# A change to a kernel

A Trainium2 kernel in raw Bass. Each change is traced through the code before it is run; then its result is given, and at the end why.

## The inputs

From the reference program:

~~~python
kernel_name = 'mk_adaln_d2_jaxref_r8_2b6df9'
~~~

The reference program's inputs, by name, type and shape:

~~~text
L0_attn_x: float32 [2, 512, 512]
L0_attn_wq: float32 [512, 4096]
L0_attn_wk: float32 [512, 1024]
L0_attn_wv: float32 [512, 1024]
L0_attn_wo: float32 [4096, 512]
L0_ffn_W: float32 [512, 512]
L0_ffn_bias: float32 [512]
L0_ffn_A: float32 [16, 16, 512]
L0_ffn_Bf: float32 [16, 512, 16]
L0_ffn_coeffs: float32 [16]
L0_ffn_scales: float32 [16]
L0_c: float32 [2, 512]
L0_wmod: float32 [512, 3072]
L1_attn_Wq_down: float32 [512, 64]
L1_attn_Wq_up: float32 [64, 512]
L1_attn_Wq_rope: float32 [512, 8192]
L1_attn_Wkv_down: float32 [512, 64]
L1_attn_Wk_up: float32 [64, 512]
L1_attn_Wv_up: float32 [64, 512]
L1_attn_Wk_rope: float32 [512, 64]
L1_attn_Wo: float32 [512, 512]
L1_ffn_base_W: float32 [512, 512]
L1_ffn_base_b: float32 [512]
L1_ffn_router_W: float32 [15, 512]
L1_ffn_router_b: float32 [15]
L1_ffn_A: float32 [8, 16, 512]
L1_ffn_B: float32 [8, 512, 16]
L1_ffn_expert_map: int32 [15]
L1_c: float32 [2, 512]
L1_wmod: float32 [512, 3072]
~~~

## The kernel

This version passes the check below. Parts that the changes do not touch are left out, as marked.

~~~python
from contextlib import ExitStack
import concourse.bass as bass
from concourse import mybir
F32 = mybir.dt.float32
F32R = mybir.dt.float32r
I32 = mybir.dt.int32
ALU = mybir.AluOpType
ACT = mybir.ActivationFunctionType
AX = mybir.AxisListType
P = 128
B, S, D = 2, 512, 512
KT = D // P
TB = S // P
NT = B * TB
EPS = 1e-5
HQ, HKV, HD = 32, 8, 128
GQ = HQ // HKV
NPROJ = GQ + 2
TURNS = NPROJ + 1
TURN = {"K": 0, "V": 1, "Q0": 2, "Q1": 3, "Vt": 4, "Q2": 5, "Q3": 6}
MASKED = -1e30
ER0 = 256
# ... lines 23 to 32 stand in the diff
def exists(v, n):
    return not isinstance(v, int) or 0 <= v < n
def wait(eng, sem, v):
    if not isinstance(v, int) or v > 0:
        eng.wait_ge(sem, v)
def adaln_two_layers(nc, a, out):
    x_in, out_t = (v.rearrange("b (t p) d -> p (b t) d", p=P) for v in (a["L0_attn_x"], out))
    scratch = lambda name, shape: nc.dram_tensor(name, shape, F32, kind="Internal").ap()
    qc_d = scratch("qc_d", (B, H1, CR, S))
    kc_d = scratch("kc_d", (B, H1, CR, S))
    o_d = scratch("o_d", (B, H1, 2, 8, S))
    ctx = ExitStack()
    with ctx:
        def sbuf_in(stack):
            return lambda name, shape, dt=F32: stack.enter_context(nc.sbuf_tensor(name, shape, dt))
        sb = sbuf_in(ctx)
        sem = lambda name: ctx.enter_context(nc.semaphore(name))
        bank = [ctx.enter_context(nc.psum_tensor(f"bank{i}", [P, 512], F32)) for i in range(8)]
        x = sb("x", [P, NT, D])
# ... lines 52 to 64 stand in the diff
        var_eps = sb("var_eps", [P, NT])
        std = sb("std", [P, NT])
        rstd = sb("rstd", [P, NT])
        l0 = ctx.enter_context(ExitStack())
        sb0 = sbuf_in(l0)
# ... lines 70 to 157 left out
        wst = sb1("wst", [P, 2, KT, P])
# ... lines 159 to 166 left out
        l1.close()
        pre.close()
        f1 = ctx.enter_context(ExitStack())
# ... lines 170 to 187 stand in the diff
        full2 = sbh("full2", [P, 4, S])
        lg = sbh("lg", [P, NT, NR])
        lmax = sbh("lmax", [P, NT])
        lsum = sbh("lsum", [P, NT])
        lrec = sbh("lrec", [P, NT])
        prob = sbh("prob", [P, NT, NR])
        cmpg = sbh("cmpg", [P, NT, NR, NR])
# ... lines 195 to 200 stand in the diff
        lh_hi = sbh("lh_hi", [P, B * S], F32R)
# ... lines 202 to 208 stand in the diff
        la = sbh("la", [P, D])
# ... lines 210 to 217 stand in the diff
        bbias = sbh("bbias", [P, D])
        rbias = sbh("rbias", [P, NR])
        emap_i = sbh("emap_i", [16, 1], I32)
        emap = sbh("emap", [16, 1])
        ecol = sbh("ecol", [16, P])
        ehot = sbh("ehot", [16, P])
        before = sbh("before", [P, NR, NR])
        g1.close()
        NORM = [(xn0, full0, 0, 0), (xn1, full1, 0, 2), (xn1, full1, 1, 0), (xn2, full2, 1, 2)]
# ... lines 227 to 233 stand in the diff
        gate_step, gate_rows, gate_bc, gate_ready = (sem(n) for n in ("gate_step", "gate_rows", "gate_bc", "gate_ready"))
        ln_stats, ln_aggr, ln_eps, ln_std, ln_rstd, ln_norm, ln_trans, ln_full, ln_hi, ln_lo, ln_lo_odd = (
            sem(f"ln_{n}") for n in ("stats", "aggr", "eps", "std", "rstd", "norm", "trans", "full", "hi", "lo", "lo_odd"))
        kv_loaded, q_loaded, wo_loaded = sem("kv_loaded"), sem("q_loaded"), sem("wo_loaded")
        w_hi_done, w_split, wo_hi_done, wo_split = sem("w_hi_done"), sem("w_split"), sem("wo_hi_done"), sem("wo_split")
        proj_done, proj_free = sem("proj_done"), sem("proj_free")
        rope_sum, rope_hi, rope_split, v_hi_done = sem("rope_sum"), sem("rope_hi"), sem("rope_split"), sem("v_hi_done")
        scores0, rowmax0, masked0, exp0, rden0, probs0 = (sem(n) for n in ("scores0", "rowmax0", "masked0", "exp0", "rden0", "probs0"))
        trans0, pT_hi_done, pT_split, pv0 = sem("trans0"), sem("pT_hi_done"), sem("pT_split"), sem("pv0")
        oT_hi_done, oT_split, wo_mm, wo_gated, attn0_added = (sem(n) for n in ("oT_hi_done", "oT_split", "wo_mm", "wo_gated", "attn0_added"))
        f_loaded, f_cw, f_er_mm, f_er, f_as, fbias_loaded = (sem(n) for n in ("f_loaded", "f_cw", "f_er_mm", "f_er", "f_as", "fbias_loaded"))
        f_tr, f_trs, f_mg, f_hi, f_split = (sem(n) for n in ("f_tr", "f_trs", "f_mg", "f_hi", "f_split"))
        f_mm, f_bias, f_gated, f_added = (sem(n) for n in ("f_mm", "f_bias", "f_gated", "f_added"))
        pre_loaded, pre_hi, pre_split, lat_mm, lat_ready = (sem(n) for n in ("pre_loaded", "pre_hi", "pre_split", "lat_mm", "lat_ready"))
        kr_mm, kr_hi_done, kr_split, zeroed = sem("kr_mm"), sem("kr_hi_done"), sem("kr_split"), sem("zeroed")
        c_mm, c_hi_done, c_split, vc_mm, vc_ready = (sem(n) for n in ("c_mm", "c_hi_done", "c_split", "vc_mm", "vc_ready"))
        c_stored = [sem(f"c_stored{i}") for i in range(4)]
        wr_loaded = [sem(f"wr_loaded{i}") for i in range(2)]
        wr_hi_done, wr_split = sem("wr_hi_done"), sem("wr_split")
        qr_mm, q2_hi, q1_hi, q1_split = sem("qr_mm"), sem("q2_hi"), sem("q1_hi"), sem("q1_split")
        mc_loaded, k2c_loaded, m_loaded = ([sem(f"{n}{i}") for i in range(2)] for n in ("mc_loaded", "k2c_loaded", "m_loaded"))
        ones_set = sem("ones_set")
# ... lines 256 to 268 stand in the diff
        def wait_norm(eng, ph, b):
            eng.wait_ge(ln_lo, NT // 2 * ph + TB // 2 * (b + 1))
            eng.wait_ge(ln_lo_odd, NT // 2 * ph + TB // 2 * (b + 1))
# ... lines 272 to 276 left out
            return bank[4][0:2 * 32] if l == 0 else bank[2][0:2 * 32]
        USES = [(0, 1, 2, 3, 4, 5), (0, 1, 3, 4, 2, 5)]
        COLS_USED = [(2, 5), (2, 4)]
# ... lines 280 to 287 stand in the diff
        wr_v = a["L1_attn_Wq_rope"].rearrange("(k p) n -> p k n", p=P)
        wmod_v = [a[f"L{l}_wmod"].rearrange("(p k) n -> p k n", k=KT) for l in range(2)]
        W_TILE = {"K": 0, "V": 1, "Q0": 2, "Q1": 3, "Q2": 4, "Q3": 5}
        ROPE_NO = {"K": 0, "Q0": 1, "Q1": 2, "Q2": 3, "Q3": 4}
        block = ctx.enter_context(nc.Block())
        @block.sync
        def _(sp):
# ... lines 295 to 301 stand in the diff
                sp.dma_start(WM[l][:, i % 3], wmod_v[l][:, :, c * D:(c + 1) * D]).then_inc(wm_loaded[i % 3], 16)
            def hold(semaphore, v):
                if not isinstance(v, int) or v > 0:
# ... lines 305 to 312 left out
            def load_wo(n):
                if exists(n, HKV):
                    hold(wo_split, n)
# ... lines 316 to 322 stand in the diff
            load_wmod(0, 2)
            sp.dma_start(rope_cos[:], a["rope_cos"]).then_inc(rope_loaded, 16)
            sp.dma_start(rope_sin[:], a["rope_sin"]).then_inc(rope_loaded, 16)
            sp.dma_start(window[:], a["window_mask"]).then_inc(rope_loaded, 16)
# ... lines 327 to 333 left out
            sp.wait_ge(w_split, 6 * HKV)
            sp.wait_ge(wo_split, HKV)
# ... lines 336 to 366 left out
            def store_content(m):
                for b in range(B):
                    for w, (dst, order) in enumerate(((qc_d, (0, 1, 0)), (kc_d, (0, 0, 1)))):
                        i = 2 * b + w
                        sp.wait_ge(c_split, 4 * m + i + 1)
                        for g, half in enumerate(order):
                            src = (c_hi, c_lo)[half][:, i].bitcast(F32)
# ... lines 374 to 429 left out
                store_content(u + 4)
            for u in range(0, 6):
# ... lines 432 to 460 stand in the diff
            for k in range(KT):
                sp.dma_start(lb[:, k], a["L1_ffn_B"].rearrange("e (k p) r -> k p e r", p=P)[k]).then_inc(g_loaded, 16)
            for dst, name in ((bbias, "L1_ffn_base_b"), (rbias, "L1_ffn_router_b")):
                sp.dma_start(dst[:], a[name].rearrange("(o n) -> o n", o=1).partition_broadcast(P)
                             .rearrange("p o n -> p (o n)")).then_inc(g_loaded, 16)
            sp.dma_start(emap_i[0:NR], a["L1_ffn_expert_map"].rearrange("(e o) -> e o", o=1)).then_inc(g_loaded, 16)
# ... lines 467 to 475 left out
        def _(pool):
            def split_weights(n, tiles):
                for m in tiles:
                    pool.wait_ge(w_hi_done, 6 * n + m + 1)
                    src = st_kv[:, m] if m < 2 else st_q[:, :, (m - 2) * HD:(m - 1) * HD]
# ... lines 481 to 484 left out
            def rope(half, name, b):
# ... lines 486 to 490 left out
                hi, lo = (kT_hi[:, b], kT_lo[:, b]) if name == "K" else (qT_hi[b][:, ROPE_NO[name] - 1], qT_lo[b][:, ROPE_NO[name] - 1])
# ... lines 492 to 541 left out
            for t in range(NT):
                pool.wait_ge(f_gated, t + 1)
                pool.tensor_tensor(x[:, t], x[:, t], fg[:, t % 2], ALU.add).then_inc(f_added, 1)
                if t == 1:
                    for i, (src, hi, lo) in enumerate(((dn, dn_hi, dn_lo), (kr, kr_hi, kr_lo))):
                        pool.wait_ge(pre_hi, i + 1)
                        pool.tensor_tensor(lo[:], src[:], hi[:].bitcast(F32), ALU.subtract).then_inc(pre_split, 1)
            if True:
# ... lines 550 to 561 left out
                pool.memset(vp[:, :, :, :, HD1:2 * HD1], 1.0).then_inc(zeroed, 1)
                def split_rope_weights(p, par):
                    if exists(p, PAIRS):
                        pool.wait_ge(wr_hi_done, p + 1)
# ... lines 566 to 574 stand in the diff
            for b in range(B):
                norm(3, b)
            if True:
                for t in range(NT):
                    pool.wait_ge(g_gated, t + 1)
                    pool.tensor_tensor(x[:, t], x[:, t], gg[:, t % 2], ALU.add).then_inc(g_added, 1)
        @block.scalar
        def _(act):
            act.wait_ge(cond_loaded, 32)
            act.activation(silu_e[:], cT[:], ACT.Exp, scale=-1.0).then_inc(silu_exp, 1)
            def mod_rows(l, chunks):
                for c in chunks:
# ... lines 587 to 590 left out
                    act.activation(MODROW[l][:, ROW_SLOT[c]], bank[2 + c % 2][:], ACT.Copy).then_inc(mod_row, 1)
# ... lines 592 to 596 left out
            def norm_std(ph, b):
                act.wait_ge(ln_eps, B * ph + b + 1)
                act.activation(std[:, TB * b:TB * b + TB], var_eps[:, TB * b:TB * b + TB], ACT.Sqrt).then_inc(ln_std, 1)
            def norm(ph, b):
# ... lines 601 to 603 left out
                for j in range(KT * b, KT * b + KT):
# ... lines 605 to 607 left out
                    act.activation(full[:, j % 4], norm_bank(j)[:], ACT.Identity, bias=modc[:, l, v, k, b:b + 1],
                                   scale=modc[:, l, v + 1, k, b:b + 1]).then_inc(ln_full, 1)
# ... lines 610 to 614 left out
            def rope_high(half, name, b):
                r = 5 * half + ROPE_NO[name]
                act.wait_ge(rope_sum, r + 1)
                hi = kT_hi[:, b] if name == "K" else qT_hi[b][:, ROPE_NO[name] - 1]
# ... lines 619 to 702 left out
            if True:
# ... lines 704 to 731 left out
                def q_high_again(z, k):
                    if exists(z, UNITS):
                        act.wait_ge(q2_hi, z + 1)
                        act.activation(q1[0:ROPE, k % 4, 0], q2[0:ROPE, k % 4, 0], ACT.Copy)
                        act.activation(q1[ROPE:P, k % 4, 1], q2[ROPE:P, k % 4, 1], ACT.Copy).then_inc(q1_hi, 1)
                def period(u, k, pair):
                    q_high(u + 2, k + 2)
                    for s in range(8):
                        if s == 6:
                            q_high_again(u + 2, k + 2)
                        if s == 2:
                            if exists(u - 1, UNITS):
                                act.wait_ge(pv1, 2 * u + 1)
                                wait(act, o_stored[(k + 1) % 2], 64 * pair(-1))
                                act.activation(ost[:, (k + 1) % 2], bank[7][:], ACT.Copy).then_inc(o_copied, 1)
                        if exists(u, UNITS):
                            act.wait_ge(scores1, 8 * u + s + 1)
                            wait(act, pv1, 2 * u + s // 4)
                            act.activation(pT[:, s], bank[s % 4][:], ACT.Exp, scale=float((HD1 + ROPE) ** -0.5)).then_inc(exp1, 1)
                for u in range(-3, 6):
# ... lines 752 to 794 stand in the diff
        @block.vector
        def _(dve):
            dve.wait_ge(silu_exp, 1)
            dve.tensor_scalar(silu_d[:], silu_e[:], 1.0, None, ALU.add).then_inc(silu_step, 1)
# ... lines 799 to 805 left out
            def mod_cols(l, half):
                dve.wait_ge(mod_used, 6 * l + COLS_USED[l][half])
                src = col_bank(l, half).rearrange("p (v k b) -> p v k b", v=2, k=KT)
                dve.tensor_copy(modc[:, l, 2 * half], src[:, 0])
                dve.tensor_scalar(modc[:, l, 2 * half + 1], src[:, 1], 1.0, None, ALU.add).then_inc(col_ready, 1)
            def clamp_gates(l):
                src, sign, g = gate_sums(l), GSIGN[l][0:2 * 32], GROWS[l]
                dve.wait_ge(mod_used, 6 * l + 6)
                dve.tensor_scalar(sign, src, 0.0, 2.0, ALU.is_ge, ALU.mult).then_inc(gate_step, 1)
                dve.wait_ge(gate_step, 3 * l + 1)
                dve.tensor_scalar(sign, sign, -1.0, None, ALU.add).then_inc(gate_step, 1)
                dve.wait_ge(gate_step, 3 * l + 2)
                dve.tensor_tensor(g[:], src, sign, ALU.mult).then_inc(gate_step, 1)
# ... lines 819 to 828 stand in the diff
                    dve.bn_aggr(mean_var[:, t], stats[:, t]).then_inc(ln_aggr, 1)
                dve.wait_ge(ln_aggr, NT * ph + TB * (b + 1))
                at = slice(TB * b, TB * b + TB)
                dve.tensor_scalar(var_eps[:, at], mean_var[:, at, 1], EPS, None, ALU.add).then_inc(ln_eps, 1)
            def norm_rows(ph, b):
                at = slice(TB * b, TB * b + TB)
                dve.wait_ge(ln_std, B * ph + b + 1)
                dve.reciprocal(rstd[:, at], std[:, at]).then_inc(ln_rstd, 1)
                dve.wait_ge(ln_rstd, B * ph + b + 1)
                for t in range(TB * b, TB * b + TB):
                    dve.tensor_scalar(NORM[ph][0][:, t], x[:, t], mean_var[:, t, 0:1], rstd[:, t:t + 1], ALU.subtract, ALU.mult)\
                       .then_inc(ln_norm, 1)
            def norm_split(ph, b):
                at = slice(b * S, (b + 1) * S)
                for j in range(KT * b, KT * b + KT):
                    dve.wait_ge(ln_full, NT * ph + j + 1)
                    dve.tensor_copy(hT_hi[:, j % KT, at], NORM[ph][1][:, j % 4]).then_inc(ln_hi, 1)
                    if j % 2 == 0:
                        dve.wait_ge(ln_hi, NT * ph + j + 1)
                        dve.tensor_tensor(hT_lo[:, j % KT, at], NORM[ph][1][:, j % 4], hT_hi[:, j % KT, at].bitcast(F32),
                                          ALU.subtract).then_inc(ln_lo, 1)
            def split_weights(n, tiles):
                for m in tiles:
                    src = st_kv[:, m] if m < 2 else st_q[:, :, (m - 2) * HD:(m - 1) * HD]
# ... lines 853 to 864 left out
            def evacuate(half, name, b):
                e = TURNS * half + TURN[name]
                ps = bank[6 + (b + TURN[name]) % 2]
# ... lines 868 to 881 left out
            def mask(slot, qb):
# ... lines 883 to 886 left out
                for h in range(GQ):
                    ps = bank[h // 2][:, (h % 2) * 2 * P:(h % 2 + 1) * 2 * P]
# ... lines 889 to 1030 left out
            if True:
                def split_rope_weights(p, par, use):
                    if exists(p, PAIRS):
                        dve.wait_ge(wr_loaded[par], 16 * use + 16)
                        wait(dve, qr_mm, 2 * p - 2)
                        dve.tensor_copy(wr_hi[:, par], wst[:, par]).then_inc(wr_hi_done, 1)
# ... lines 1037 to 1054 left out
                def maxima(w, k, use):
                    if exists(w, UNITS):
                        wait(dve, m_loaded[k % 2], 32 * use)
# ... lines 1058 to 1063 left out
                def values(v, k, pair):
                    if exists(v, UNITS):
                        wait(dve, pv1, 2 * v - 1)
# ... lines 1067 to 1069 left out
                def period(u, k, pair, quad):
                    q_low(u + 2, k + 2)
                    if k % 2 == 0:
                        split_rope_weights(pair(4), (k // 2) % 2, quad(4))
                    values(u + 1, k + 1, pair(1))
                    maxima(u + 2, k + 2, pair(2))
                for u in range(-3, 6):
# ... lines 1077 to 1136 stand in the diff
                def chain(ins):
                    step[0] += 1
                    ins.then_inc(r_step, 1)
# ... lines 1140 to 1146 stand in the diff
                dve.wait_ge(r_exp, 1)
                chain(dve.tensor_reduce(lsum[:], prob[:], AX.X, ALU.add))
                chain(dve.reciprocal(lrec[:], lsum[:]))
                chain(dve.tensor_tensor(prob[:], prob[:], over(lrec[:]), ALU.mult))
# ... lines 1151 to 1164 left out
                dve.tensor_tensor(kept[:, :, 0:NR], rank[:], prob[:], ALU.mult).then_inc(r_kept, 1)
# ... lines 1166 to 1180 left out
        def _(pe):
            def mm3(ps, pairs, inc=None):
                n = len(pairs)
                for i, (lh_, ll, rh, rl) in enumerate(pairs):
                    pe.matmul(ps, lh_, rh, start=(i == 0), stop=False)
                    pe.matmul(ps, lh_, rl, start=False, stop=False)
                    e = pe.matmul(ps, ll, rh, start=False, stop=(i == n - 1))
                if inc is not None:
                    e.then_inc(inc, 1)
# ... lines 1190 to 1229 left out
            def project(half, name, b, n):
                e = TURNS * half + TURN[name]
                ps = bank[6 + (b + TURN[name]) % 2]
# ... lines 1233 to 1243 left out
            def scores(slot, half, b, qb):
# ... lines 1245 to 1249 left out
                for h in range(GQ):
                    q = slice(qb * P, (qb + 1) * P)
                    ps = bank[h // 2][:, (h % 2) * 2 * P:(h % 2 + 1) * 2 * P]
# ... lines 1253 to 1390 left out
            if True:
# ... lines 1392 to 1418 left out
                def rope_queries(z, k, pair, ks, first, last):
                    if exists(z, UNITS):
                        par, b = pair % 2 if isinstance(pair, int) else None, k % 2
                        par = (k % 4) // 2
# ... lines 1423 to 1488 left out
                for u in range(-3, 6):
                    period(u, u % 4, lambda n, u=u: (u + n) // 2)
                    if u < 0:
# ... lines 1492 to 1532 stand in the diff
            pe.wait_ge(g_lo, KT + 3)
# ... lines 1534 to 1546 stand in the diff
                    pe.matmul(bank[t][:], hT_hi[:, k, at], bwT_hi[:, k], start=(k == 0), stop=False)
                    pe.matmul(bank[t][:], hT_hi[:, k, at], bwT_lo[:, k], start=False, stop=False)
                    pe.matmul(bank[t][:], hT_lo[:, k, at], bwT_hi[:, k], start=False, stop=False)
            def lora(t):
                at = slice(t * P, (t + 1) * P)
                pe.matmul(bank[t][:], lh_hi[:, at], lbT_hi[:], start=False, stop=False)
                pe.matmul(bank[t][:], lh_hi[:, at], lbT_lo[:], start=False, stop=False)
                pe.matmul(bank[t][:], lh_lo[:, at], lbT_hi[:], start=False, stop=True).then_inc(g_mm, 1)
            for t in range(TB):
                base(t)
# ... lines 1557 to 1568 stand in the diff
            for t in range(TB, NT):
                base(t)
                lora(t)
def shape_constants():
    import numpy as np
# ... lines 1574 to 1579 left out
    return {
        "identity": np.eye(P, dtype=np.float32),
        "rope_cos": np.concatenate([cos, cos]).astype(np.float32),
        "rope_sin": np.concatenate([sin, -sin]).astype(np.float32),
        "window_mask": np.where(np.concatenate([j > i, j <= i], axis=1), 0.0, MASKED).astype(np.float32),
# ... lines 1585 to 1591 stand in the diff
_INS = ["L0_attn_x", "L0_attn_wq", "L0_attn_wk", "L0_attn_wv", "L0_attn_wo", "L0_ffn_W", "L0_ffn_bias", "L0_ffn_A", "L0_ffn_Bf",
        "L0_ffn_coeffs", "L0_ffn_scales", "L0_c", "L0_wmod", "L1_attn_Wq_down", "L1_attn_Wq_up", "L1_attn_Wq_rope",
        "L1_attn_Wkv_down", "L1_attn_Wk_up", "L1_attn_Wv_up", "L1_attn_Wk_rope", "L1_attn_Wo", "L1_ffn_base_W", "L1_ffn_base_b",
# ... lines 1595 to 1607 left out
~~~

## The check

Each version is built for the chip and then run in the instruction-level simulator with its race detector on. The run must end, and the outputs must be finite and agree with the reference within bounds. A version can fail by a data race, a semaphore race, a deadlock, NaN or inf, wrong values, a read of memory that it has not written, or a refusal by the build. The simulator fills memory that was never written with NaN and refuses most reads of bytes that still belong to an earlier tile. The race detector takes semaphore waits and drains, with what follows from them, as order. Queue order serves between TensorE's matmuls and transposes, except in the row-tile case below; on another engine it does not order a compute instruction's write after an earlier compute instruction's read, whatever the distance. It also counts as data races, when nothing orders them, two engines on one PSUM bank and 32-partition quadrant, reads included; two matmuls from different row tiles of one tiling mode into one bank and quadrant; and two Pool instructions in which different Q7 cores both read or both write the same 16 partitions, the cores being counted from each operand's start partition. A wait on an engine's compute instruction covers its earlier compute instructions. Most reads of SBUF or PSUM bytes last written under another tensor's name are refused, padding included.

## Change 1, to the kernel above

~~~diff
--- before.py
+++ after.py
@@ -23,10 +23,12 @@
 H1, HD1, LAT, ROPE = 128, 4, 64, 64
 PAIRS = H1 // 2
 UNITS = PAIRS * B
+TAIL = UNITS - 10
 CR = 3 * HD1
 SLOTS = [(0, 0), (0, 1), (1, 0), (1, 1), (0, 2), (0, 3), (1, 2), (1, 3)]
 E1, R1 = 8, 16
 F_PAD = 256
+G_PAD = 1280
 W_PAD = 720
 NR = 2 * E1 - 1
 SCALING = 2.0
@@ -52,13 +54,16 @@
         hT_hi = sb("hT_hi", [P, KT, B * S], F32R)
         hT_lo = sb("hT_lo", [P, KT, B * S], F32R)
         ident = sb("ident", [P, P])
-        sel = sb("sel", [P, B, P])
-        rowsum = sb("rowsum", [P, 32])
-        grows0 = sb("grows0", [2 * 32, D])
         cT = sb("cT", [P, 2, B, KT])
         silu_e = sb("silu_e", [P, 2, B, KT])
         silu_d = sb("silu_d", [P, 2, B, KT])
-        silu = sb("silu", [P, 2, KT, 32])
+        rowsum = sb("rowsum", [P, 32])
+        with ExitStack() as early:
+            sbe = sbuf_in(early)
+            silu = sbe("silu", [P, 2, KT, 32])
+            sel = sbe("sel", [P, B, P])
+            grows0 = sbe("grows0", [2 * 32, D])
+        dnm1 = sb("dnm1", [P, 2, S])
         modc = sb("modc", [P, 2, 4, KT, B])
         stats = sb("stats", [P, NT, 6])
         mean_var = sb("mean_var", [P, NT, 2])
@@ -170,18 +175,17 @@
         sbg = sbuf_in(f1)
         oo_hi = sbg("oo_hi", [P, KT - 1, B * S], F32R)
         oo_lo = sbg("oo_lo", [P, KT - 1, B * S], F32R)
-        num = sbg("num", [P, 2, S])
-        dnm = sbg("dnm", [P, 2, S])
-        sbg("o_pad", [P, 1024])
+        num0 = sbg("num0", [P, 2, S])
+        dnm0 = sbg("dnm0", [P, 2, S])
+        num1 = sbg("num1", [P, 2, S])
         oo3_hi = sbg("oo3_hi", [P, B * S], F32R)
         oo3_lo = sbg("oo3_lo", [P, B * S], F32R)
         num3 = sbg("num3", [P, B, 2, S])
         dnm3 = sbg("dnm3", [P, B, 2, S])
-        wo1 = sbg("wo1", [P, KT, D])
-        wo1_hi = sbg("wo1_hi", [P, KT, D], F32R)
-        wo1_lo = sbg("wo1_lo", [P, KT, D], F32R)
         og = sbg("og", [P, 2, D])
         f1.close()
+        wo1_hi, wo1_lo = hT_hi[:, :, 0:D], hT_hi[:, :, D:2 * D]
+        SUMS = [((num0, num1)[n % 2], (dnm0, dnm1)[n % 2]) for n in range(B * (KT - 1))] + [(num3[:, b], dnm3[:, b]) for b in range(B)]
         g1 = ctx.enter_context(ExitStack())
         sbh = sbuf_in(g1)
         xn2 = sbh("xn2", [P, NT, D])
@@ -195,6 +199,7 @@
         cmpe = sbh("cmpe", [P, NT, NR, NR])
         rank = sbh("rank", [P, NT, NR])
         kept = sbh("kept", [P, NT, 16])
+        lpart = sbh("lpart", [P, B * S])
         keptT = sbh("keptT", [16, B * S])
         wexp = sbh("wexp", [P, B * S])
         lh = sbh("lh", [P, B * S])
@@ -202,7 +207,7 @@
         lh_lo = sbh("lh_lo", [P, B * S], F32R)
         gu = sbh("gu", [P, 2, D])
         gg = sbh("gg", [P, 2, D])
-        sbh("g_pad", [P, 5120])
+        sbh("g_pad", [P, G_PAD])
         bw = sbh("bw", [P, KT, D])
         bwT_hi = sbh("bwT_hi", [P, KT, D], F32R)
         bwT_lo = sbh("bwT_lo", [P, KT, D], F32R)
@@ -210,8 +215,7 @@
         laT_hi = sbh("laT_hi", [P, KT, P], F32R)
         laT_lo = sbh("laT_lo", [P, KT, P], F32R)
         rw = sbh("rw", [16, D])
-        rwT_hi = sbh("rwT_hi", [P, KT, P], F32R)
-        rwT_lo = sbh("rwT_lo", [P, KT, P], F32R)
+        rwT = sbh("rwT", [P, KT, 32])
         lb = sbh("lb", [P, KT, E1, R1])
         lbT_hi = sbh("lbT_hi", [P, D], F32R)
         lbT_lo = sbh("lbT_lo", [P, D], F32R)
@@ -227,7 +231,8 @@
         WM, MODROW, ROW_SLOT = (wm0, wm1), (modrow0, modrow1), (0, 1, 2, 0, 1, 3)
         GROWS, GSIGN = (grows0, grows1), (gated, gsign1)
         GATE_CHUNKS = (2, 5)
-        x_loaded, ident_loaded, cond_loaded, rope_loaded = (sem(n) for n in ("x_loaded", "ident_loaded", "cond_loaded", "rope_loaded"))
+        x_loaded = [sem(f"x_loaded{b}") for b in range(B)]
+        ident_loaded, cond_loaded, rope_loaded = (sem(n) for n in ("ident_loaded", "cond_loaded", "rope_loaded"))
         silu_zeroed, silu_exp, silu_step = sem("silu_zeroed"), sem("silu_exp"), sem("silu_step")
         wm_loaded = [sem(f"wm_loaded{i}") for i in range(3)]
         mod_mm, mod_row, mod_used, col_ready = (sem(n) for n in ("mod_mm", "mod_row", "mod_used", "col_ready"))
@@ -256,13 +261,13 @@
         max_mm, max_done, m_turned = sem("max_mm"), sem("max_done"), sem("m_turned")
         scores1, exp1, pv1, vp_ready, o_copied = (sem(n) for n in ("scores1", "exp1", "pv1", "vp_ready", "o_copied"))
         o_stored = [sem(f"o_stored{i}") for i in range(2)]
-        num_loaded, num3_loaded = sem("num_loaded"), [sem(f"num3_loaded{b}") for b in range(B)]
+        sums_loaded = [sem(f"sums_loaded{i}") for i in range(4)]
         o_step, oo_hi_done, oo_split = sem("o_step"), sem("oo_hi_done"), sem("oo_split")
         wo1_loaded, wo1_hi_done, wo1_split, wo1_mm, wo1_gated, attn1_added = (
             sem(n) for n in ("wo1_loaded", "wo1_hi_done", "wo1_split", "wo1_mm", "wo1_gated", "attn1_added"))
         g_loaded, g_tr, g_hi, g_lo, g_const = (sem(n) for n in ("g_loaded", "g_tr", "g_hi", "g_lo", "g_const"))
-        r_mm, r_step, r_exp, r_kept, r_ktr, r_ktc = (
-            sem(n) for n in ("r_mm", "r_step", "r_exp", "r_kept", "r_ktr", "r_ktc"))
+        r_part, r_copied, r_mm, r_step, r_exp, r_kept, r_ktr, r_ktc = (
+            sem(n) for n in ("r_part", "r_copied", "r_mm", "r_step", "r_exp", "r_kept", "r_ktr", "r_ktc"))
         r_wmm, r_wexp, r_hmm, r_hfull, r_hhi, r_hlo = (sem(n) for n in ("r_wmm", "r_wexp", "r_hmm", "r_hfull", "r_hhi", "r_hlo"))
         g_mm, g_bias, g_gated, g_added, stored = (sem(n) for n in ("g_mm", "g_bias", "g_gated", "g_added", "stored"))
         spare = sem("spare")
@@ -280,8 +285,8 @@
         GATE_BANKS = [(4, 5), (0, 1), (2, 3), (0, 1)]
         def g_bank(i):
             ps = bank[i % 4][:]
-            return ps if i != 5 else ps.rearrange("p (k n) -> p k n", k=KT)[:, :, 0:NR]
-        X_READY = [(x_loaded, 16 * NT), (attn0_added, NT * HKV), (f_added, NT), (attn1_added, NT)]
+            return ps if i != KT + 2 else ps.rearrange("p (k n) -> p k n", k=KT)[:, :, 0:NR]
+        X_ADDED = [(attn0_added, NT * HKV), (f_added, NT), (attn1_added, NT)]
         wq, wk, wv, wo = a["L0_attn_wq"], a["L0_attn_wk"], a["L0_attn_wv"], a["L0_attn_wo"]
         wq_v, wk_v, wv_v = (w.rearrange("(k p) n -> p k n", p=P) for w in (wq, wk, wv))
         wo_v = wo.rearrange("(h p) n -> p h n", p=P)
@@ -295,7 +300,7 @@
             sp.dma_start(cT[:, 0], a["L0_c"].rearrange("b (p k) -> p b k", k=KT)).then_inc(cond_loaded, 16)
             sp.dma_start(cT[:, 1], a["L1_c"].rearrange("b (p k) -> p b k", k=KT)).then_inc(cond_loaded, 16)
             for t in range(NT):
-                sp.dma_start(x[:, t], x_in[:, t]).then_inc(x_loaded, 16)
+                sp.dma_start(x[:, t], x_in[:, t]).then_inc(x_loaded[t // TB], 16)
             def load_wmod(l, c):
                 i = 6 * l + c
                 wait(sp, mod_mm, i - 2)
@@ -316,7 +321,7 @@
                     sp.dma_start(st_wo[:], wo_v[:, bass.ts(n, GQ)]).then_inc(wo_loaded, 16)
             sp.dma_start(ident[:], a["identity"]).then_inc(ident_loaded, 16)
             sp.dma_start(sel[:], a["batch_rows"].rearrange("p (b m) -> p b m", b=B)).then_inc(ident_loaded, 16)
-            sp.dma_start(rowsum[:], a["batch_columns"]).then_inc(ident_loaded, 16)
+            sp.dma_start(rowsum[:], a["four_identities"]).then_inc(ident_loaded, 16)
             load_wmod(0, 0)
             load_wmod(0, 1)
             load_kv(0)
@@ -432,29 +437,39 @@
                 period(u, u % 4)
             for i in range(4):
                 sp.wait_ge(c_stored[i], 48 * KT)
-            with sp.Fori(1, UNITS // 4 - 2) as g:
+            with sp.Fori(1, UNITS // 4 - 3) as g:
                 G[0] = g
                 for k in range(2, 6):
                     period(4 * g + k, k)
-            def load_sums(dst_num, dst_den, b, m, loaded):
+            def load_sums(n):
+                b, m = n % 2, n // 2
                 for par in range(2):
-                    for dst, r in ((dst_num, 0), (dst_den, HD1)):
-                        sp.dma_start(dst[:, par], o_d[b, 32 * m:32 * m + 32, par, r:r + HD1]).then_inc(loaded, 16)
-            for u in range(UNITS - 6, UNITS + 1):
+                    for dst, r in zip(SUMS[n], (0, HD1)):
+                        sp.dma_start(dst[:, par], o_d[b, 32 * m:32 * m + 32, par, r:r + HD1])\
+                          .then_inc(sums_loaded[n % 2 if m < KT - 1 else 2 + b], 16)
+            def load_wo1(ks):
+                for k in ks:
+                    sp.dma_start(wst[:, k % 2].rearrange("p k n -> p (k n)"), a["L1_attn_Wo"].rearrange("(k p) n -> k p n", p=P)[k])\
+                      .then_inc(wo1_loaded, 16)
+            for i in range(2):
+                sp.wait_ge(o_stored[i], 64 * 48)
+            for u in range(TAIL, UNITS + 1):
                 period(u, u % 4)
-                n = u - (UNITS - 6)
-                if n < 6:
-                    if n == 0:
-                        for i in range(2):
-                            sp.wait_ge(o_stored[i], 64 * 48)
-                    wait(sp, oo_split, n)
-                    load_sums(num, dnm, n % 2, n // 2, num_loaded)
-            sp.wait_ge(o_copied, UNITS)
-            sp.dma_start(wo1[:], a["L1_attn_Wo"].rearrange("(k p) n -> p k n", p=P)).then_inc(wo1_loaded, 16)
+                n = u - TAIL
+                if n < B * (KT - 1):
+                    wait(sp, oo_split, n - 1)
+                    load_sums(n)
+                if u == UNITS - 5:
+                    sp.wait_ge(wr_split, PAIRS)
+                    load_wo1((0, 1))
+                if u == UNITS - 2:
+                    sp.wait_ge(wo1_split, 2)
+                    load_wo1((2, 3))
             for i in range(2):
                 sp.wait_ge(o_stored[i], 64 * PAIRS)
+            sp.wait_ge(o_copied, UNITS)
             for b in range(B):
-                load_sums(num3[:, b], dnm3[:, b], b, KT - 1, num3_loaded[b])
+                load_sums(B * (KT - 1) + b)
             sp.dma_start(bw[:], a["L1_ffn_base_W"].rearrange("(k p) d -> p k d", p=P)).then_inc(g_loaded, 16)
             sp.dma_start(la[:], a["L1_ffn_A"].rearrange("e r d -> (e r) d")).then_inc(g_loaded, 16)
             sp.dma_start(rw[0:NR], a["L1_ffn_router_W"]).then_inc(g_loaded, 16)
@@ -566,9 +581,46 @@
                         pool.tensor_tensor(wr_lo[:, par], wst[:, par], wr_hi[:, par].bitcast(F32), ALU.subtract).then_inc(wr_split, 1)
                 split_rope_weights(0, 0)
                 split_rope_weights(1, 1)
-                with pool.Fori(0, PAIRS // 2 - 1) as g:
+                with pool.Fori(0, PAIRS // 2 - 2) as g:
                     split_rope_weights(2 * g + 2, 0)
                     split_rope_weights(2 * g + 3, 1)
+                split_rope_weights(PAIRS - 2, 0)
+            def sums_add(n):
+                b, m = n % 2, n // 2
+                o, d = SUMS[n]
+                pool.wait_ge(sums_loaded[n % 2 if m < KT - 1 else 2 + b], 64 * (m + 1) if m < KT - 1 else 64)
+                pool.tensor_tensor(o[:, 0], o[:, 0], o[:, 1], ALU.add).then_inc(o_step, 1)
+                pool.tensor_tensor(d[:, 0], d[:, 0], d[:, 1], ALU.add).then_inc(o_step, 1)
+            def sums_times(n):
+                o, d = SUMS[n]
+                pool.wait_ge(o_step, 4 * n + 3)
+                pool.tensor_tensor(o[:, 0], o[:, 0], d[:, 1], ALU.mult).then_inc(o_step, 1)
+            def sums_low(n):
+                b, m = n % 2, n // 2
+                at = slice(b * S, (b + 1) * S)
+                lo, hi = (oo_lo[:, m, at], oo_hi[:, m, at]) if m < KT - 1 else (oo3_lo[:, at], oo3_hi[:, at])
+                pool.wait_ge(oo_hi_done, n + 1)
+                pool.tensor_tensor(lo, SUMS[n][0][:, 0], hi.bitcast(F32), ALU.subtract).then_inc(oo_split, 1)
+            def wo1_low(ks):
+                for k in ks:
+                    pool.wait_ge(wo1_hi_done, k + 1)
+                    pool.tensor_tensor(wo1_lo[:, k], wst[:, k % 2].rearrange("p k n -> p (k n)"), wo1_hi[:, k].bitcast(F32), ALU.subtract)\
+                        .then_inc(wo1_split, 1)
+            early = B * (KT - 1)
+            sums_add(0)
+            for n in range(early):
+                sums_times(n)
+                if n == 2:
+                    split_rope_weights(PAIRS - 1, 1)
+                if n + 1 < early:
+                    sums_add(n + 1)
+                sums_low(n)
+            wo1_low((0, 1))
+            wo1_low((2, 3))
+            for n in range(early, B * KT):
+                sums_add(n)
+                sums_times(n)
+                sums_low(n)
             for t in range(NT):
                 pool.wait_ge(wo1_gated, t + 1)
                 pool.tensor_tensor(x[:, t], x[:, t], og[:, t % 2], ALU.add).then_inc(attn1_added, 1)
@@ -752,43 +804,53 @@
                     period(u, u % 4, lambda n, u=u: (u + n) // 2)
                     if u < 0:
                         content_high(u + 4)
-                with act.Fori(1, UNITS // 4 - 2) as g:
+                with act.Fori(1, UNITS // 4 - 3) as g:
                     for k in range(2, 6):
                         period(4 * g + k, k, lambda n, k=k: 2 * g + (k + n) // 2)
                 def sums_high(n):
                     b, m = n % 2, n // 2
                     at = slice(b * S, (b + 1) * S)
                     act.wait_ge(o_step, 4 * n + 4)
-                    src = num[:, 0] if m < KT - 1 else num3[:, b, 0]
+                    src = SUMS[n][0][:, 0]
                     dst = oo_hi[:, m, at] if m < KT - 1 else oo3_hi[:, at]
                     act.activation(dst, src, ACT.Copy).then_inc(oo_hi_done, 1)
-                for u in range(UNITS - 6, UNITS + 1):
+                def wo1_high(ks):
+                    act.wait_ge(qr_mm, UNITS)
+                    act.wait_ge(wo1_loaded, 16 * (ks[-1] + 1))
+                    for k in ks:
+                        act.activation(wo1_hi[:, k], wst[:, k % 2].rearrange("p k n -> p (k n)"), ACT.Copy).then_inc(wo1_hi_done, 1)
+                for u in range(TAIL, UNITS + 1):
                     period(u, u % 4, lambda n, u=u: (u + n) // 2)
-                    if u > UNITS - 6:
-                        sums_high(u - (UNITS - 5))
+                    if 0 <= u - TAIL - 2 < B * (KT - 1):
+                        sums_high(u - TAIL - 2)
+                    if u == UNITS - 3:
+                        wo1_high((0, 1))
+                    if u == UNITS - 1:
+                        wo1_high((2, 3))
             if True:
-                act.wait_ge(wo1_loaded, 16)
-                for k in range(KT):
-                    act.activation(wo1_hi[:, k], wo1[:, k], ACT.Copy).then_inc(wo1_hi_done, 1)
                 for b in range(B):
                     sums_high(6 + b)
                 for i, dst in enumerate([*(bwT_hi[:, k] for k in range(KT)), laT_hi[:].rearrange("p k n -> p (k n)"),
-                                         rwT_hi[:, :, 0:NR], lbT_hi[:]]):
+                                         lbT_hi[:]]):
                     act.wait_ge(g_tr, i + 1)
                     act.activation(dst, g_bank(i), ACT.Copy).then_inc(g_hi, 1)
-                    if i == KT - 1:
-                        for b in range(B):
-                            norm_std(3, b)
+                    if i == 0:
+                        norm_std(3, 0)
+                    if i == KT + 1:
+                        norm_std(3, 1)
                 for b in range(B):
                     norm(3, b)
+                for b in range(B):
+                    act.wait_ge(r_part, b + 1)
+                    act.activation(lpart[:, b * S:(b + 1) * S], bank[(7, 4)[b]][:], ACT.Copy).then_inc(r_copied, 1)
                 act.wait_ge(r_step, 3)
                 act.activation(prob[:], lg[:], ACT.Exp).then_inc(r_exp, 1)
                 for b in range(B):
                     act.wait_ge(r_ktr, b + 1)
-                    act.activation(keptT[0:NR, b * S:(b + 1) * S], bank[(7, 4)[b]][0:NR], ACT.Copy).then_inc(r_ktc, 1)
+                    act.activation(keptT[0:NR, b * S:(b + 1) * S], bank[(4, 7)[b]][0:NR], ACT.Copy).then_inc(r_ktc, 1)
                 for b in range(B):
                     act.wait_ge(r_wmm, b + 1)
-                    act.activation(wexp[:, b * S:(b + 1) * S], bank[(7, 4)[b]][:], ACT.Copy, scale=SCALING).then_inc(r_wexp, 1)
+                    act.activation(wexp[:, b * S:(b + 1) * S], bank[(4, 7)[b]][:], ACT.Copy, scale=SCALING).then_inc(r_wexp, 1)
                 for b in range(B):
                     act.wait_ge(r_hfull, b + 1)
                     act.activation(lh_hi[:, b * S:(b + 1) * S], lh[:, b * S:(b + 1) * S], ACT.Copy).then_inc(r_hhi, 1)
@@ -819,10 +881,13 @@
                 dve.wait_ge(gate_step, 3 * l + 3)
                 dve.scalar_tensor_tensor(g[:], g[:], 0.25, sign, ALU.max, ALU.mult).then_inc(gate_rows, 1)
             def norm_stats(ph, b):
-                ready, count = X_READY[ph]
                 tiles = range(TB * b, TB * b + TB)
                 for t in tiles:
-                    dve.wait_ge(ready, count if ph == 0 else count - NT + t + 1)
+                    if ph == 0:
+                        dve.wait_ge(x_loaded[b], 16 * TB)
+                    else:
+                        added, count = X_ADDED[ph - 1]
+                        dve.wait_ge(added, count - NT + t + 1)
                     dve.bn_stats(stats[:, t], x[:, t]).then_inc(ln_stats, 1)
                 for t in tiles:
                     dve.wait_ge(ln_stats, NT * ph + t + 1)
@@ -1077,60 +1142,54 @@
                     period(u, u % 4, lambda n, u=u: (u + n) // 2, lambda n, u=u: (u + n) // 4)
                     if u < 0:
                         content_low(u + 4)
-                with dve.Fori(1, UNITS // 4 - 2) as g:
+                with dve.Fori(1, UNITS // 4 - 3) as g:
                     for k in range(2, 6):
                         period(4 * g + k, k, lambda n, k=k: 2 * g + (k + n) // 2, lambda n, k=k: g + (k + n) // 4)
-                def sums(n):
-                    b, m = n % 2, n // 2
-                    at = slice(b * S, (b + 1) * S)
-                    o, d = (num, dnm) if m < KT - 1 else (num3[:, b], dnm3[:, b])
-                    lo, hi = (oo_lo[:, m, at], oo_hi[:, m, at]) if m < KT - 1 else (oo3_lo[:, at], oo3_hi[:, at])
-                    if m < KT - 1:
-                        dve.wait_ge(num_loaded, 64 * (n + 1))
-                    else:
-                        dve.wait_ge(num3_loaded[b], 64)
-                    dve.tensor_tensor(d[:, 0], d[:, 0], d[:, 1], ALU.add).then_inc(o_step, 1)
-                    dve.tensor_tensor(o[:, 0], o[:, 0], o[:, 1], ALU.add).then_inc(o_step, 1)
+                def sums_reciprocal(n):
                     dve.wait_ge(o_step, 4 * n + 2)
+                    o, d = SUMS[n]
                     dve.reciprocal(d[:, 1], d[:, 0]).then_inc(o_step, 1)
-                    dve.wait_ge(o_step, 4 * n + 3)
-                    dve.tensor_tensor(o[:, 0], o[:, 0], d[:, 1], ALU.mult).then_inc(o_step, 1)
-                    dve.wait_ge(oo_hi_done, n + 1)
-                    dve.tensor_tensor(lo, o[:, 0], hi.bitcast(F32), ALU.subtract).then_inc(oo_split, 1)
-                for u in range(UNITS - 6, UNITS):
+                for u in range(TAIL, UNITS):
                     period(u, u % 4, lambda n, u=u: (u + n) // 2, lambda n, u=u: (u + n) // 4)
-                    if u > UNITS - 6:
-                        sums(u - (UNITS - 5))
-                sums(5)
+                    if 0 <= u - TAIL - 1 < B * (KT - 1):
+                        sums_reciprocal(u - TAIL - 1)
+                for n in range(B * (KT - 1), B * KT):
+                    sums_reciprocal(n)
             if True:
-                for k in range(KT):
-                    dve.wait_ge(wo1_hi_done, k + 1)
-                    dve.tensor_tensor(wo1_lo[:, k], wo1[:, k], wo1_hi[:, k].bitcast(F32), ALU.subtract).then_inc(wo1_split, 1)
-                sums(6)
-                sums(7)
                 dve.wait_ge(gate_ready, 4)
                 dve.wait_ge(o_copied, UNITS)
-                dve.memset(rwT_hi[:].bitcast(F32), 0.0)
-                dve.memset(rwT_lo[:].bitcast(F32), 0.0).then_inc(g_const, 1)
+                dve.memset(rwT[:], 0.0).then_inc(g_const, 1)
                 dve.wait_ge(g_loaded, 16 * 12)
                 dve.tensor_copy(emap[0:NR], emap_i[0:NR]).then_inc(g_const, 1)
                 dve.wait_ge(g_const, 2)
                 dve.tensor_scalar(ehot[0:NR], ecol[0:NR], emap[0:NR, 0:1], None, ALU.is_equal).then_inc(g_const, 1)
-                for t in range(NT):
+                def gate_attention1(t):
                     dve.wait_ge(wo1_mm, t + 1)
                     wait(dve, attn1_added, t - 1)
                     dve.tensor_tensor(og[:, t % 2], bank[t][:], gate[:, 1, t // TB], ALU.mult).then_inc(wo1_gated, 1)
-                    if t == 5:
-                        norm_stats(3, 0)
-                norm_stats(3, 1)
-                for i, (hi, lo) in enumerate([*((bwT_hi[:, k], bwT_lo[:, k]) for k in range(KT)),
-                                              (laT_hi[:].rearrange("p k n -> p (k n)"), laT_lo[:].rearrange("p k n -> p (k n)")),
-                                              (rwT_hi[:, :, 0:NR], rwT_lo[:, :, 0:NR]), (lbT_hi[:], lbT_lo[:])]):
+                low = [*((bwT_hi[:, k], bwT_lo[:, k]) for k in range(KT)),
+                       (laT_hi[:].rearrange("p k n -> p (k n)"), laT_lo[:].rearrange("p k n -> p (k n)")), (lbT_hi[:], lbT_lo[:])]
+                def weights_low1(i):
+                    hi, lo = low[i]
                     dve.wait_ge(g_hi, i + 1)
                     dve.tensor_tensor(lo, g_bank(i), hi.bitcast(F32), ALU.subtract).then_inc(g_lo, 1)
-                    if i == KT - 1:
-                        norm_rows(3, 0)
-                        norm_rows(3, 1)
+                for t in range(TB + 1):
+                    gate_attention1(t)
+                norm_stats(3, 0)
+                gate_attention1(TB + 1)
+                weights_low1(0)
+                weights_low1(1)
+                gate_attention1(TB + 2)
+                weights_low1(2)
+                weights_low1(3)
+                gate_attention1(TB + 3)
+                norm_rows(3, 0)
+                norm_stats(3, 1)
+                weights_low1(KT)
+                weights_low1(KT + 1)
+                norm_rows(3, 1)
+                dve.wait_ge(g_tr, KT + 3)
+                dve.tensor_copy(rwT[:, :, 0:NR], g_bank(KT + 2)).then_inc(g_lo, 1)
                 norm_split(3, 0)
                 norm_split(3, 1)
                 step = [0]
@@ -1140,7 +1199,7 @@
                     dve.wait_ge(r_step, step[0])
                 over = lambda v: v.unsqueeze(2).broadcast_to([P, NT, NR])
                 dve.wait_ge(r_mm, 1)
-                chain(dve.tensor_tensor(lg[:], bank[4][:, 0:NT * 16].rearrange("p (t n) -> p t n", n=16)[:, :, 0:NR],
+                chain(dve.tensor_tensor(lg[:], bank[7][:, 0:NT * 16].rearrange("p (t n) -> p t n", n=16)[:, :, 0:NR],
                                         rbias[:].unsqueeze(1).broadcast_to([P, NT, NR]), ALU.add))
                 chain(dve.tensor_reduce(lmax[:], lg[:], AX.X, ALU.max))
                 chain(dve.tensor_tensor(lg[:], lg[:], over(lmax[:]), ALU.subtract))
@@ -1492,41 +1551,55 @@
                         content(u + 4)
                     if u == -1:
                         pe.wait_ge(c_split, 4 * KT)
-                with pe.Fori(1, UNITS // 4 - 2) as g:
+                with pe.Fori(1, UNITS // 4 - 3) as g:
                     for k in range(2, 6):
                         period(4 * g + k, k, lambda n, k=k: 2 * g + (k + n) // 2)
-                for u in range(UNITS - 6, UNITS + 1):
+                for u in range(TAIL, UNITS + 1):
                     period(u, u % 4, lambda n, u=u: (u + n) // 2)
             pe.wait_ge(o_copied, UNITS)
             pe.wait_ge(wo1_split, KT)
             pe.wait_ge(oo_split, 6)
-            for t in range(NT):
+            def first_heads(t):
                 at = slice(t * P, (t + 1) * P)
                 for k in range(KT - 1):
                     pe.matmul(bank[t][:], oo_hi[:, k, at], wo1_hi[:, k], start=(k == 0), stop=False)
                     pe.matmul(bank[t][:], oo_hi[:, k, at], wo1_lo[:, k], start=False, stop=False)
                     pe.matmul(bank[t][:], oo_lo[:, k, at], wo1_hi[:, k], start=False, stop=False)
-            for t in range(NT):
+            def last_heads(t):
                 at = slice(t * P, (t + 1) * P)
                 pe.wait_ge(oo_split, 7 + t // TB)
                 pe.matmul(bank[t][:], oo3_hi[:, at], wo1_hi[:, KT - 1], start=False, stop=False)
                 pe.matmul(bank[t][:], oo3_hi[:, at], wo1_lo[:, KT - 1], start=False, stop=False)
                 pe.matmul(bank[t][:], oo3_lo[:, at], wo1_hi[:, KT - 1], start=False, stop=True).then_inc(wo1_mm, 1)
+            def turn_base(i):
+                pe.wait_ge(wo1_gated, i + 1)
+                for o in range(KT):
+                    e = pe.transpose(bank[i][:, o * P:(o + 1) * P], bw[:, o, i * P:(i + 1) * P], ident[:])
+                e.then_inc(g_tr, 1)
+            for t in range(TB + 1):
+                first_heads(t)
+            for t in range(TB + 1):
+                last_heads(t)
+            first_heads(TB + 1)
+            last_heads(TB + 1)
             pe.wait_ge(g_loaded, 16 * 12)
-            for i in range(KT + 3):
-                if i < KT:
-                    pe.wait_ge(wo1_gated, i + 1)
-                    for o in range(KT):
-                        e = pe.transpose(bank[i][:, o * P:(o + 1) * P], bw[:, o, i * P:(i + 1) * P], ident[:])
-                else:
-                    pe.wait_ge(g_lo, i - 3)
-                    for k in range(KT):
-                        if i == KT:
-                            e = pe.transpose(bank[0][:, k * P:(k + 1) * P], la[:, k * P:(k + 1) * P], ident[:])
-                        elif i == KT + 1:
-                            e = pe.transpose(bank[1][:, k * P:k * P + NR], rw[0:NR, k * P:(k + 1) * P], ident[0:NR, 0:NR])
-                        else:
-                            e = pe.transpose(bank[2][:, k * P:(k + 1) * P], lb[:, k].rearrange("p e r -> p (e r)"), ident[:])
+            turn_base(0)
+            turn_base(1)
+            first_heads(TB + 2)
+            last_heads(TB + 2)
+            turn_base(2)
+            turn_base(3)
+            first_heads(TB + 3)
+            last_heads(TB + 3)
+            for i in range(KT, KT + 3):
+                pe.wait_ge(g_lo, i - 3)
+                for k in range(KT):
+                    if i == KT:
+                        e = pe.transpose(g_bank(i)[:, k * P:(k + 1) * P], la[:, k * P:(k + 1) * P], ident[:])
+                    elif i == KT + 1:
+                        e = pe.transpose(g_bank(i)[:, k * P:(k + 1) * P], lb[:, k].rearrange("p e r -> p (e r)"), ident[:])
+                    else:
+                        e = pe.transpose(g_bank(i)[:, k], rw[0:NR, k * P:(k + 1) * P], ident[0:NR, 0:NR])
                 e.then_inc(g_tr, 1)
             pe.wait_ge(wo1_gated, NT)
             norm(3, 0)
@@ -1534,13 +1607,19 @@
             norm(3, 1)
             for b in range(B):
                 wait_norm(pe, 3, b)
-                for t in range(TB * b, TB * b + TB):
-                    at = slice(t * P, (t + 1) * P)
-                    mm3(bank[4][:, 16 * t:16 * t + 16], [(hT_hi[:, k, at], hT_lo[:, k, at], rwT_hi[:, k, 0:16], rwT_lo[:, k, 0:16])
-                                                         for k in range(KT)], r_mm if t == NT - 1 else None)
+                at = slice(b * S, (b + 1) * S)
+                for i, h in enumerate((hT_hi, hT_lo)):
+                    for k in range(KT):
+                        e = pe.matmul(bank[(7, 4)[b]][32 * k:32 * k + 32, :], rwT[:, k], h[:, k, at].bitcast(F32), start=(i == 0), stop=(i == 1))
+                e.then_inc(r_part, 1)
             for b in range(B):
                 at = slice(b * S, (b + 1) * S)
                 mm3(bank[5 + b][:], [(laT_hi[:, k], laT_lo[:, k], hT_hi[:, k, at], hT_lo[:, k, at]) for k in range(KT)], r_hmm)
+            for b in range(B):
+                pe.wait_ge(r_copied, b + 1)
+                for t in range(TB * b, TB * b + TB):
+                    e = pe.matmul(bank[7][:, 16 * t:16 * t + 16], lpart[:, t * P:(t + 1) * P], rowsum[:, 0:16], start=True, stop=True)
+            e.then_inc(r_mm, 1)
             def base(t):
                 at = slice(t * P, (t + 1) * P)
                 for k in range(KT):
@@ -1557,12 +1636,12 @@
             pe.wait_ge(r_kept, 1)
             for b in range(B):
                 for t in range(TB):
-                    e = pe.transpose(bank[(7, 4)[b]][0:16, t * P:(t + 1) * P], kept[:, TB * b + t], ident[:])
+                    e = pe.transpose(bank[(4, 7)[b]][0:16, t * P:(t + 1) * P], kept[:, TB * b + t], ident[:])
                 e.then_inc(r_ktr, 1)
             pe.wait_ge(g_const, 3)
             for b in range(B):
                 pe.wait_ge(r_ktc, b + 1)
-                pe.matmul(bank[(7, 4)[b]][:], ehot[0:NR], keptT[0:NR, b * S:(b + 1) * S], start=True, stop=True).then_inc(r_wmm, 1)
+                pe.matmul(bank[(4, 7)[b]][:], ehot[0:NR], keptT[0:NR, b * S:(b + 1) * S], start=True, stop=True).then_inc(r_wmm, 1)
             pe.wait_ge(r_hlo, B)
             for t in range(TB):
                 lora(t)
@@ -1585,7 +1664,7 @@
         "lora_expand": (np.arange(16)[:, None] == np.arange(ER0)[None, :] // 16).astype(np.float32),
         "batch_rows": np.broadcast_to((np.arange(P)[:, None] % 32 == np.arange(B)[None, :])[:, :, None], (P, B, P)).reshape(P, B * P)
         .astype(np.float32),
-        "batch_columns": ((np.arange(P)[:, None] % 32 == np.arange(32)[None, :]) & (np.arange(32)[None, :] < B)).astype(np.float32),
+        "four_identities": (np.arange(P)[:, None] % 32 == np.arange(32)[None, :]).astype(np.float32),
         "expert_of_column": np.broadcast_to(np.arange(P) // R1, (16, P)).astype(np.float32),
         "entry_before": (n[None, :] < n[:, None]).astype(np.float32),
     }
~~~

### Trace

1. The diff in order.
- Constants: `TAIL = UNITS - 10`, `G_PAD`.
- SBUF: `silu`, `sel`, `grows0` move into a closed stack under `dnm1`; `rowsum` stays permanent.
- f1: `num0`, `dnm0`, `num1` replace `num`, `dnm` and the pad; `wo1*` goes; `wo1_hi`/`wo1_lo` become views of `hT_hi`.
- g1: `lpart` is new, `g_pad` shrinks, and one `rwT [P,KT,32]` replaces the hi/lo pair.
- Semaphores: `x_loaded[b]`, `sums_loaded[4]`, `r_part`, `r_copied`.
- `g_bank` and `X_ADDED` change, and the `batch_columns` constant becomes `four_identities`.
- SP: the loop is shorter, the tail starts at `TAIL`, and `load_sums(n)` and `load_wo1` go through `wst`.
- Pool: the last two rope splits are peeled; sum adds, multiplies and lows plus the wo1 lows move here.
- ACT: the tail gains `wo1_high`, and `lpart` copies are added.
- DVE: `sums_reciprocal` only in the tail, then a new order of gating and weight lows.
- PE: the tail range, heads mixed with turns, the router as four column tiles, and `bank[(4,7)[b]]` for kept rows.

2. Overlay `dnm1`: silu 2·4·32·4 = 1024 B, sel 1024 B, grows0 2048 B, in all 4096 B, exactly `dnm1`. Could the first load (n = 1, u = 119) land before the PE reads `sel`? SP waits `o_stored` 64·48 first, which rests on stores of `ost` after `o_copied` and hence `pv1`. A wait on a PE instruction covers earlier ones. The layer-1 gate matmuls stand in left-out lines, so the position is not shown; nothing printed contradicts it.

3. `four_identities`: columns 2 to 31 now pick rows that were masked before. Those rows come from the zero-padded part of `silu`, and `sel` takes only rows with p % 32 equal to b. The values used do not change.

4. Router. For b = 0, `bank[7][32k:32k+32]` gets `rwT[:,k]`.T times hT_hi, then hT_lo. Each k is its own quadrant; i = 0 starts, i = 1 adds. The Trainium skill's PSUM page clears written-bits per bank and quadrant, so the four groups do not disturb each other. The reduction out[token,n] = Σ_p lpart[p,token]·(p%32==n) is the sum over k. Bank 7 is rewritten only after `r_copied` 1, and `r_mm` is raised once at the end. Column 15 is zero, since `rwT` was memset before its copy (`g_const` 2 waited between). It closes.

5. Weight turns. PE i = 4, 5, 6 use banks 0, 1, 2 after `g_lo` 1, 2, 3. `low` has six entries; the `rwT` copy makes the seventh, and PE waits `g_lo` KT+3 = 7. ACT: `norm_std(3,0)` after i = 0 needs `ln_eps` 7, which DVE gives before `weights_low1(0)`; `norm_std(3,1)` after i = 5 needs 8, given before `weights_low1(4)`. No cycle here. `norm_rows(3,0)` writes `xn2` over `oo_hi`, but only after `wo1_mm` 8. It closes.

6. Space: f1 now ends at 65536 B from its base. `bw` starts at about 78912 B, above `og`. Where `wst` lies in l1 is left out, so whether `bw` or `num3` meets it cannot be settled.

7. Loop bounds. PAIRS = 64, UNITS = 128, TAIL = 118. `Fori(1, 29)` covers g = 1..28, whose last trip is u = 114..117. The tail begins at 118 on SP, ACT, DVE and PE. Pool: `Fori(0, 30)` covers p = 2..61, then `split_rope_weights(PAIRS - 2, 0)` is p = 62, and p = 63 follows at n == 2. All 64 pairs are covered.

8. Does Pool's new straight-line order fit DVE's? DVE makes a pair's high half in `if k % 2 == 0: split_rope_weights(pair(4), ...)` with `pair(4) = (u + 4) // 2`.
- u = -2: p = 1; u = 0: p = 2, so p = 0 must come from a left-out lead call.
- u = 118: k = 2, p = 61, `wr_hi_done` 62.
- u = 119: k = 3, none.
- u = 120: k = 0, p = 62, `wr_hi_done` 63.
- u = 122: p = 63, `wr_hi_done` 64.

9. The DVE tail runs `period(u)` and then `sums_reciprocal(u - TAIL - 1)`. At u = 119 that is `sums_reciprocal(0)`, which does `dve.wait_ge(o_step, 2)`. The only increments giving 1 and 2 are Pool's two adds in `sums_add(0)`.

10. Pool reaches `sums_add(0)` only after `split_rope_weights(PAIRS - 2, 0)`. That call does `pool.wait_ge(wr_hi_done, p + 1)` with p = 62, thus 63. Value 63 comes in DVE's `period(120)`, behind the wait of step 9 in DVE's own stream. Pool waits for DVE at u = 120, while DVE at the end of u = 119 waits for Pool.

11. Could anything else raise either semaphore? `wr_hi_done` is incremented once per DVE split. An extra lead call for p = 1 would put it one ahead, but `period(-2)` already makes p = 1, and Pool's `p + 1` counts one per pair. `o_step` gets its third and fourth counts of each n from the reciprocal and the multiply, both after the adds. Nothing printed breaks the cycle.

12. The p = 63 call for comparison: it stands after `sums_times(2)` (reciprocal at u = 121) and before `sums_add(3)` (reciprocal after u = 122's period, which holds the p = 63 split). That one is satisfiable. The p = 62 call would need the reciprocal of n = 0 to come after u = 120's period, and it comes one unit earlier.

13. Consequences: DVE never enters u = 120, so `q_low`, `maxima` and `values` stop there; ACT and PE soon starve. The old code had no such cycle: DVE did the sums itself, and Pool only split weights.

14. Weighing: the uncertain matters are hidden placements (`wst`, the PE's last read of `sel`). The cycle of steps 9 and 10 is independent of timing and met on every schedule. The forecast is a hang in the tail between Pool and DVE.

Verdict before the run: it deadlocks (chance of passing: 5 in 100).

### Result

The version deadlocked.

~~~text
DeadlockException: Deadlock detected!
simulate(): machine quiescent with 20 timeline(s) still parked — deadlock:
  core 0 I-1336: parked on SemWait { wait: SyncWait { sync_type: semaphore, id: 193, ant_name: Some("wr_hi_done"), wait_mode: sem_ge_imm, wait_value: Some(63), wait_reg: None }, receive_overhead_ns: 35 }
  core 0 I-2555: parked on SemWait { wait: SyncWait { sync_type: semaphore, id: 209, ant_name: Some("scores1"), wait_mode: sem_ge_imm, wait_value: Some(966), wait_reg: None }, receive_overhead_ns: 4 }
  core 0 I-4636: parked on SemWait { wait: SyncWait { sync_type: semaphore, id: 220, ant_name: Some("o_step"), wait_mode: sem_ge_imm, wait_value: Some(2), wait_reg: None }, receive_overhead_ns: 7 }
[cut]
~~~

## Trying a fix

Steps 9 and 10 found it: `wr_hi_done` 63 is Pool's p = 62 split, `o_step` 2 is DVE's `sums_reciprocal(0)`. `scores1` 966 is starved ACT at unit 120; the message is cut. Pool must issue `sums_add(0)` first, then split p = 62 before `sums_add(1)`.

~~~diff
--- before.py
+++ after.py
@@ -585,5 +585,4 @@
                     split_rope_weights(2 * g + 2, 0)
                     split_rope_weights(2 * g + 3, 1)
-                split_rope_weights(PAIRS - 2, 0)
             def sums_add(n):
                 b, m = n % 2, n // 2
@@ -611,4 +610,6 @@
             for n in range(early):
                 sums_times(n)
+                if n == 0:
+                    split_rope_weights(PAIRS - 2, 0)
                 if n == 2:
                     split_rope_weights(PAIRS - 1, 1)
~~~

`sums_add(0)` now frees DVE into unit 120, whose split gives 63 before `sums_reciprocal(1)` asks for Pool's next adds. This has the same shape as p = 63 at n == 2. All 64 splits remain, in order, and no space changes. The risk is a left-out wait in the PE's rope step, or an overlap of `wst` with `bw` or `num3` that the deadlock hid. Chance of passing: 80 in 100.

The patched version passed the check.

The run confirms that moving the pair 62 split ends the deadlock in the simulator; the patched version was not run on a chip. The patch cures the fault by reordering Pool's queue, adding no wait and giving up no part of the change. Pool's adds for n = 1 now stand behind that split. The pair 63 call already had a fitting place, and the printed code shows no other place to mend.

## Why change 1 failed

The deciding rule comes from the code and the message: two in-order queues must not hold waits that need each other's later instructions. Before the change DVE made its own sums and waited there for nothing from Pool, so those sums did not limit how far Pool's splits could trail DVE. A chip would hang as well, since the Trainium skill's page on debugging hangs lists unsatisfiable semaphore waits as a cause; not run.

The trace in hindsight. Steps 8 to 10 decided it and hold. Step 12 rightly clears the pair 63 call, whose place at n = 2 the patched version keeps. Step 1 is wrong in one detail: only `load_wo1` goes through `wst`, while `load_sums(n)` writes the `SUMS` tiles; the deciding steps do not rest on it. Step 2 (the PE's last read of `sel`), step 3 (the padding of `silu`) and step 6 (where `wst` lies) rested on left-out lines. The patched version leaves those parts unchanged, so its pass settles them for the checker only.

To carry over. When work moves to another engine's in-order queue, check for each wait there that the increment it needs does not stand, on the producer's queue, behind a wait that, directly or through other queues, needs something this queue issues later. Peeled last iterations need this check unit by unit.
